# Input loading split into more, earlier pieces for the layer-norm statistics, and an early square root on the Scalar engine

A Trainium2 kernel in raw Bass, reviewed for correctness before it was run.

## The reference

~~~python
import numpy as np
import jax
import jax.numpy as jnp
def _softmax(x, axis=-1):
    return jax.nn.softmax(x, axis=axis)
def _gelu(x):
    return jax.nn.gelu(x, approximate=True)
def _silu(x):
    return jax.nn.silu(x)
def _sigmoid(x):
    return jax.nn.sigmoid(x)
def _layernorm(x, axis=-1, eps=1e-05):
    m = jnp.mean(x, axis=axis, keepdims=True)
    v = jnp.var(x, axis=axis, keepdims=True)
    return (x - m) / jnp.sqrt(v + eps)
def _scatter_add(tgt, idx, src, axis=0):
    return tgt.at[idx].add(src)
def _segment_sum(src, seg, n):
    return jax.ops.segment_sum(src, seg, n)
kernel_name = 'mk_gnn_preln_d1_gnn_r8_425aab'
def setup_inputs(seed: int=0):
    np.random.seed(seed)
    _w = jnp.asarray
    def _rec_inputs():
        import jax
        import jax.numpy as jnp
        _gk = jax.random.key(seed)
        x = -0.000202 + 1 * jax.random.normal(jax.random.fold_in(_gk, 1), (12500, 128), jnp.float32)
        _s = jax.random.randint(jax.random.fold_in(_gk, 2), (100000,), 0, 12500, jnp.int32)
        _d = jax.random.randint(jax.random.fold_in(_gk, 3), (100000,), 0, 12500, jnp.int32)
        _loop = jnp.arange(12500, dtype=jnp.int32)
        src = jnp.concatenate([_s, _d, _loop])
        dst = jnp.concatenate([_d, _s, _loop])
        _o = jnp.argsort(dst, stable=True)
        src = src[_o]
        dst = dst[_o]
        edge_attr_16 = 0.000254156 + 0.999948 * jax.random.normal(jax.random.fold_in(_gk, 11), (212500, 16), jnp.float32)
        return (x, src, dst, edge_attr_16)
    x, src, dst, edge_attr_16 = _rec_inputs()
    def _L0_gnn_setup():
        import jax, jax.numpy as jnp
        import numpy as np
        N, E = (6250, 100000)
        D, ED, L = (128, 16, 3)
        key = jax.random.key(seed)
        ks = jax.random.split(key, 16)
        inp = {'x': jax.random.normal(ks[0], (N, D), jnp.float32), 'edge_index': jax.random.randint(ks[1], (2, E), 0, N, jnp.int64), 'edge_attr': jax.random.normal(ks[2], (E, ED), jnp.float32), 'enc_w': jax.random.normal(ks[3], (D, D), jnp.float32) / np.sqrt(D), 'enc_b': jnp.zeros((D,), jnp.float32), 'edge_w': jax.random.normal(ks[4], (L, ED, D), jnp.float32) / np.sqrt(ED), 'edge_b': jnp.zeros((L, D), jnp.float32), 'mlp_w1': jax.random.normal(ks[5], (L, D, 2 * D), jnp.float32) / np.sqrt(D), 'mlp_b1': jnp.zeros((L, 2 * D), jnp.float32), 'mlp_w2': jax.random.normal(ks[6], (L, 2 * D, D), jnp.float32) / np.sqrt(2 * D), 'mlp_b2': jnp.zeros((L, D), jnp.float32), 'eps': jnp.zeros((L,), jnp.float32), 'out_w': jax.random.normal(ks[7], (D * (L + 1), D), jnp.float32) / np.sqrt(D * (L + 1)), 'out_b': jnp.zeros((D,), jnp.float32)}
        return inp
    _L0_gnn_all = _L0_gnn_setup()
    _L0_gnn_in = {k: v for k, v in _L0_gnn_all.items() if k in ('enc_w', 'enc_b', 'edge_w', 'edge_b', 'mlp_w1', 'mlp_b1', 'mlp_w2', 'mlp_b2', 'eps', 'out_w', 'out_b')}
    del _L0_gnn_all
    return {'x': x, 'src': src, 'dst': dst, 'edge_attr_16': edge_attr_16, 'L0_gnn_enc_w': _L0_gnn_in['enc_w'], 'L0_gnn_enc_b': _L0_gnn_in['enc_b'], 'L0_gnn_edge_w': _L0_gnn_in['edge_w'], 'L0_gnn_edge_b': _L0_gnn_in['edge_b'], 'L0_gnn_mlp_w1': _L0_gnn_in['mlp_w1'], 'L0_gnn_mlp_b1': _L0_gnn_in['mlp_b1'], 'L0_gnn_mlp_w2': _L0_gnn_in['mlp_w2'], 'L0_gnn_mlp_b2': _L0_gnn_in['mlp_b2'], 'L0_gnn_eps': _L0_gnn_in['eps'], 'L0_gnn_out_w': _L0_gnn_in['out_w'], 'L0_gnn_out_b': _L0_gnn_in['out_b']}
def reference(x, src, dst, edge_attr_16, L0_gnn_enc_w, L0_gnn_enc_b, L0_gnn_edge_w, L0_gnn_edge_b, L0_gnn_mlp_w1, L0_gnn_mlp_b1, L0_gnn_mlp_w2, L0_gnn_mlp_b2, L0_gnn_eps, L0_gnn_out_w, L0_gnn_out_b):
    import jax
    import jax.numpy as jnp
    def _L0_gnn_ref(x, edge_index, edge_attr, enc_w, enc_b, edge_w, edge_b, mlp_w1, mlp_b1, mlp_w2, mlp_b2, eps, out_w, out_b):
        import jax, jax.numpy as jnp
        import numpy as np
        N, E = (6250, 100000)
        D, ED, L = (128, 16, 3)
        src = edge_index[0]
        dst = edge_index[1]
        n_nodes = x.shape[0]
        n_layers = eps.shape[0]
        h = x @ enc_w + enc_b
        h_list = [h]
        for l in range(n_layers):
            e = edge_attr @ edge_w[l] + edge_b[l]
            msg = jax.nn.relu(h_list[l][src] + e)
            agg = jax.ops.segment_sum(msg, dst, num_segments=n_nodes)
            z = (1.0 + eps[l]) * h_list[l] + agg
            z = jax.nn.relu(z @ mlp_w1[l] + mlp_b1[l]) @ mlp_w2[l] + mlp_b2[l]
            h_list.append(jax.nn.relu(z))
        hcat = jnp.concatenate(h_list, axis=1)
        return hcat @ out_w + out_b
    edge_index = jnp.stack([src, dst])
    h = jnp.maximum(_layernorm(x, axis=-1), 0.0)
    x = x + _L0_gnn_ref(h, edge_index, edge_attr_16, L0_gnn_enc_w, L0_gnn_enc_b, L0_gnn_edge_w, L0_gnn_edge_b, L0_gnn_mlp_w1, L0_gnn_mlp_b1, L0_gnn_mlp_w2, L0_gnn_mlp_b2, L0_gnn_eps, L0_gnn_out_w, L0_gnn_out_b)
    return x
_drawn_inputs = setup_inputs
def setup_inputs(seed=0):
    import zlib
    import numpy as np
    out = dict(_drawn_inputs(seed))
    spreads = {'L0_gnn_enc_b': (0.0, 0.1),
     'L0_gnn_edge_b': (0.0, 0.1),
     'L0_gnn_mlp_b1': (0.0, 0.1),
     'L0_gnn_mlp_b2': (0.0, 0.1),
     'L0_gnn_eps': (0.0, 0.1),
     'L0_gnn_out_b': (0.0, 0.1)}
    factors = {}
    for name, (base, spread) in spreads.items():
        noise = np.random.default_rng([zlib.crc32(name.encode()), seed]).standard_normal(out[name].shape)
        drawn = base * np.exp(spread * noise) if base else spread * noise
        out[name] = jnp.asarray(drawn.astype(out[name].dtype))
    for name, factor in factors.items():
        out[name] = (out[name] * factor).astype(out[name].dtype)
    return out
~~~

## The kernel before

This version passed the check below.

~~~python
import concourse.bass as bass
from concourse import mybir
from contextlib import ExitStack
P = 128
D = 128
KE = 16
WIN = 64
TG = 4
GC = 2
CB = 4
TC = TG * GC
GB = GC * CB
GR = 4
UNITS = (4, 3)
TB = sum(UNITS)
def gnn_kernel(nc, x_t, src_t, dst_t, dst_g, ea_t, enc_w, enc_b, edge_w, edge_b, w1, b1, w2, b2,
               eps, out_w, out_b, out):
    f32, i32 = mybir.dt.float32, mybir.dt.int32
    ALU, ACT, AX = mybir.AluOpType, mybir.ActivationFunctionType, mybir.AxisListType
    NT = x_t.shape[1] // D
    NP = NT * P
    NI = NT // TB
    NTE = src_t.shape[1]
    NB = NTE // (TC * CB)
    NCH = NB * CB
    NG = NCH * GC
    L = w1.shape[0]
    HC = w1.shape[2] // D
    UO = (0, UNITS[0])
    PARTS = (0, NI // 4, NI // 2, NI)
    assert NT % TB == 0 and NTE % (TC * CB) == 0 and NG <= P * GR and HC == 2 and NI % 2 == 0
    h_table = nc.dram_tensor("h_table", (2 * NP, D), f32).ap()
    src_l = nc.dram_tensor("src_l", (L, P, NTE), i32).ap()
    h_rows = h_table.rearrange("(t p) d -> p t d", p=P)
    spans_dram = nc.dram_tensor("spans", (2, NG), i32).ap()
    ctx = ExitStack()
    with ctx:
        def sb(name, shape, dt=f32):
            return ctx.enter_context(nc.sbuf_tensor(name, shape, dt))
        def sem(name):
            return ctx.enter_context(nc.semaphore(name))
        def sems(name, n):
            return [sem(f"{name}{i}") for i in range(n)]
        out_acc = sb("out_acc", [P, NT, D])
        agg_t = sb("agg_t", [P, NP + WIN])
        rows = sb("rows", [P, CB, TC, D])
        msg = [sb(f"msg{i}", [P, TG, D]) for i in range(2)]
        onehot = [sb(f"onehot{i}", [P, TG, WIN]) for i in range(2)]
        attr = [sb(f"attr{i}", [KE + 1, TC * P]) for i in range(CB)]
        idx = [sb(f"idx{i}", [P, TC], i32) for i in range(CB)]
        dst_rel = sb("dst_rel", [P, NTE])
        dst_far = sb("dst_far", [P, NTE])
        dst_i = sb("dst_i", [P, NTE], i32)
        dst_n = sb("dst_n", [NG // GR, GR, TG * P], i32)
        lo = sb("lo", [NG // GR, 2, GR])
        span = sb("span", [NG // GR, GR])
        spans_i = sb("spans_i", [NG // GR, 2, GR], i32)
        base_row = sb("base_row", [1, NG], i32)
        far_row = sb("far_row", [1, NG], i32)
        span_row = sb("span_row", [1, NG], i32)
        base_all = sb("base_all", [P, NG], i32)
        span_max = sb("span_max", [1, 1], i32)
        src_i = dst_far[:, :].bitcast(i32)
        later_lo = [sb(f"later_lo{i}", [1, NB]) for i in range(2)]
        ends_i = sb("ends_i", [1, NI], i32)
        ends = sb("ends", [1, NI])
        below = dst_n[0:1, :, :].rearrange("a g e -> a (g e)").bitcast(f32)[:, 0:NB * NI]\
            .rearrange("a (b i) -> a b i", i=NI)
        no_far = sb("no_far", [1, 1])
        stop_f = sb("stop_f", [1, NB])
        node_stop = sb("node_stop", [1, NB + 1], i32)
        extra = sb("extra", [1, 1], i32)
        iota_i = sb("iota_i", [P, WIN], i32)
        iota = sb("iota", [P, WIN])
        ident = sb("ident", [P, P])
        encw = sb("encw", [P, D])
        encb = sb("encb", [P, 1])
        edgew = sb("edgew", [KE + 1, L, D])
        w1s = sb("w1s", [P, HC * D])
        w2s = sb("w2s", [P, HC, D])
        b1s = sb("b1s", [P, L * HC])
        b2s = sb("b2s", [P, L])
        outw = sb("outw", [P, L + 1, D])
        outb = sb("outb", [P, D])
        eps1 = sb("eps1", [P, L + 1])
        lneps = sb("lneps", [P, 1])
        stats = sb("stats", [P, NT, 6])
        mean = sb("mean", [P, NT])
        dif = sb("dif", [P, NT])
        var = sb("var", [P, NT])
        vs = sb("vs", [P, NT])
        std = sb("std", [P, NT])
        rstd = sb("rstd", [P, NT])
        nmr = sb("nmr", [P, NT])
        hn = [sb(f"hn{u}", [P, n, D]) for u, n in enumerate(UNITS)]
        hid = [sb(f"hid{u}", [P, HC, n * P]) for u, n in enumerate(UNITS)]
        h_t = [sb(f"h_t{u}", [P, n * P]) for u, n in enumerate(UNITS)]
        h_n = [sb(f"h_n{u}", [P, n, D]) for u, n in enumerate(UNITS)]
        bank = [ctx.enter_context(nc.psum_tensor(f"bank{i}", [P, 512], f32)) for i in range(8)]
        e_ps, agg_ps = bank[0:2], bank[2:4]
        z_ps, h_ps = bank[4:6], bank[6:8]
        turn_ps, o0_ps = e_ps, agg_ps
        tr_ps, o_ps = z_ps, h_ps
        src_up = rows[:, :, :, :].rearrange("p q t d -> p (q t d)").bitcast(i32)[:, 0:NTE]
        s_par = sem("s_par")
        s_x = sems("s_x", len(PARTS) - 1)
        s_dst = sem("s_dst")
        s_dst_t = sem("s_dst_t")
        s_span = sem("s_span")
        s_sp_out = sem("s_sp_out")
        s_sp_in = sem("s_sp_in")
        s_const = sem("s_const")
        s_cpy = sem("s_cpy")
        s_ready = sem("s_ready")
        s_src = sem("s_src")
        s_src_up = sem("s_src_up")
        s_fill = sem("s_fill")
        s_src_out = sem("s_src_out")
        s_var = sem("s_var")
        s_std = sem("s_std")
        s_stats = sem("s_stats")
        s_norm = sem("s_norm")
        hn_ready = sems("hn_ready", 2)
        hn_turned = sems("hn_turned", 2)
        hn_moved = sems("hn_moved", 2)
        outb_added = sems("outb_added", 2)
        z_done = sems("z_done", 2)
        hid_ready = sems("hid_ready", 2)
        h_done = sems("h_done", 2)
        h_ready = sems("h_ready", 2)
        seeded = sems("seeded", 2)
        tr_done = sems("tr_done", 2)
        o_done = sems("o_done", 2)
        rows_ready = sems("rows_ready", 2)
        stored = sems("stored", 2)
        o_added = sems("o_added", 2)
        s_w = sem("s_w")
        idx_in = sems("idx_in", CB)
        attr_in = sems("attr_in", CB)
        gathered = [sems(f"gathered{q}_", GC) for q in range(CB)]
        e_done = sem("e_done")
        hot = sem("hot")
        summed = sem("summed")
        msg_ready = sem("msg_ready")
        agg_done = sem("agg_done")
        added = sem("added")
        agg_all = sem("agg_all")
        f_next, f_idx, f_attr, f_rows, f_got, f_e, f_hot, f_sum, f_msg, f_agg, f_add, f_shift = (
            sem(n) for n in ("f_next", "f_idx", "f_attr", "f_rows", "f_got", "f_e", "f_hot", "f_sum", "f_msg",
                             "f_agg", "f_add", "f_shift"))
        s_out = sem("s_out")
        s_passed = {eng.engine: sem(f"s_passed_{name}") for name, eng in (
            ("pool", nc.gpsimd), ("act", nc.scalar), ("pe", nc.tensor), ("dve", nc.vector))}
        N_PAR = 9
        block = ctx.enter_context(nc.Block())
        def take(eng, s, n):
            eng.wait_ge(s, n)
            eng.sem_clear(s)
        def wait_apart(eng, s, n):
            eng.wait_ge(s, n)
            eng.sem_inc(s_passed[eng.engine], 1)
        def load_extra(eng):
            eng.wait_ge(s_ready, 1)
            return eng.value_load(extra[0:1, 0:1], min_val=0, max_val=NP // WIN + 1)
        def far_passes(eng, n, one_pass, after=None):
            with eng.If(n > 0):
                with eng.Fori(0, n):
                    one_pass()
                if after:
                    after()
        def nodes_before(eng, b, node_body):
            first = eng.value_load(node_stop[0:1, bass.ds(b, 1)], min_val=0, max_val=NI)
            stop = eng.value_load(node_stop[0:1, bass.ds(b + 1, 1)], min_val=0, max_val=NI)
            with eng.If(first < stop):
                with eng.Fori(first, stop) as i:
                    node_body(i)
        def nodes_left(eng, node_body):
            first = eng.value_load(node_stop[0:1, NB:NB + 1], min_val=0, max_val=NI)
            with eng.If(first < NI):
                with eng.Fori(first, NI) as i:
                    node_body(i)
        @block.sync
        def _(sp):
            def load_x(part):
                t = slice(PARTS[part] * TB, PARTS[part + 1] * TB)
                sp.dma_start(out_acc[:, t, :], x_t[:, t.start * D:t.stop * D].rearrange("p (t d) -> p t d", d=D))\
                  .then_inc(s_x[part], 16)
            load_x(0)
            load_x(1)
            sp.dma_start(encw[:, :], enc_w).then_inc(s_par, 16)
            sp.dma_start(encb[:, :], enc_b).then_inc(s_par, 16)
            sp.dma_start(edgew[0:KE, :, :], edge_w.rearrange("l k n -> k l n")).then_inc(s_par, 16)
            sp.dma_start(edgew[KE:KE + 1, :, :], edge_b.rearrange("(a l) n -> a l n", a=1)).then_inc(s_par, 16)
            sp.dma_start(b1s[:, :], b1).then_inc(s_par, 16)
            sp.dma_start(b2s[:, :], b2).then_inc(s_par, 16)
            sp.dma_start(outw[:, :, :], out_w.rearrange("(l k) n -> k l n", k=D)).then_inc(s_par, 16)
            sp.dma_start(outb[:, :], out_b.partition_broadcast(P)).then_inc(s_par, 16)
            sp.dma_start(eps1[:, 0:L], eps.partition_broadcast(P)).then_inc(s_par, 16)
            load_x(2)
            sp.dma_start(dst_n[:, :, :], dst_g.rearrange("c (g e) -> c g e", g=GR)).then_inc(s_dst, 16)
            sp.dma_start(src_i, src_t).then_inc(s_src, 16)
            sp.dma_start(dst_i[:, :], dst_t).then_inc(s_dst_t, 16)
            for l in range(0, L, 2):
                sp.dma_start(src_l[l, :, :], src_t).then_inc(s_src_out, 16)
            sp.wait_ge(s_span, 1)
            for i in range(2):
                sp.dma_start(spans_dram[i, :].rearrange("(c g) -> c g", g=GR), spans_i[:, i, :])\
                  .then_inc(s_sp_out, 16)
            sp.wait_ge(s_sp_out, 32)
            sp.dma_start(base_row[:, :], spans_dram[0:1, :]).then_inc(s_sp_in, 16)
            sp.dma_start(far_row[:, :], spans_dram[0:1, :]).then_inc(s_sp_in, 16)
            sp.dma_start(span_row[:, :], spans_dram[1:2, :]).then_inc(s_sp_in, 16)
            sp.dma_start(base_all[:, :], spans_dram[0, :].partition_broadcast(P)).then_inc(s_sp_in, 16)
            sp.wait_ge(s_src_up, 1)
            for l in range(1, L, 2):
                sp.dma_start(src_l[l, :, :], src_up).then_inc(s_src_out, 16)
            with sp.Fori(0, NI) as i:
                for u, w in enumerate(UNITS):
                    sp.wait_ge(rows_ready[u], i + 2)
                    sp.dma_start(h_rows[:, bass.ds(i * TB + UO[u], w), :], h_n[u][:, :, :]).then_inc(stored[u], 16)
                sp.dma_start(h_rows[:, bass.ds(i * TB + NT, TB), :],
                             x_t[:, bass.ds(i * (TB * D), TB * D)].rearrange("p (t d) -> p t d", d=D))\
                  .then_inc(s_fill, 16)
            sp.wait_ge(s_const, CB)
            sp.wait_ge(s_src_out, 16 * L)
            with sp.Fori(0, L) as l:
                layer_src = src_l[bass.ds(l, 1), :, :].rearrange("a p t -> (a p) t")
                def far_pass():
                    with sp.Fori(0, NG) as g:
                        take(sp, f_next, 1)
                        sp.dma_start(idx[0][:, 0:TG], layer_src[:, bass.ds(g * TG, TG)]).then_inc(f_idx, 16)
                        sp.dma_start(attr[0][0:KE, 0:TG * P], ea_t[:, bass.ds(g * (TG * P), TG * P)])\
                          .then_inc(f_attr, 16)
                for u in range(2):
                    sp.wait_ge(h_ready[u], l * NI + (NI + 1))
                sp.dma_start(w1s[:, :], w1[bass.ds(l, 1), :, :].rearrange("a k n -> (a k) n")).then_inc(s_w, 16)
                sp.dma_start(w2s[:, :, :], w2[bass.ds(l, 1), :, :].rearrange("a (c p) n -> (a p) c n", p=D))\
                  .then_inc(s_w, 16)
                with sp.Fori(0, NB) as b:
                    n = l * NB + b
                    for q in range(CB):
                        c = b * CB + q
                        sp.wait_ge(summed, n * GB + (q + 1) * GC)
                        sp.dma_start(idx[q][:, :], layer_src[:, bass.ds(c * TC, TC)]).then_inc(idx_in[q], 16)
                        sp.dma_start(attr[q][0:KE, :], ea_t[:, bass.ds(c * (TC * P), TC * P)])\
                          .then_inc(attr_in[q], 16)
                far_passes(sp, load_extra(sp), far_pass)
            with sp.Fori(0, NI) as i:
                for u, w in enumerate(UNITS):
                    tile = i * TB + UO[u]
                    sp.wait_ge(o_added[u], i + (L * NI + 2))
                    sp.dma_start(out[:, bass.ds(tile * D, w * D)].rearrange("p (t d) -> p t d", d=D),
                                 out_acc[:, bass.ds(tile, w), :]).then_inc(s_out, 16)
            sp.wait_ge(s_out, 16 * 2 * NI)
        @block.gpsimd
        def _(g):
            for q in range(CB):
                g.memset(attr[q][:, :], 1.0).then_inc(s_const, 1)
            g.memset(ident[:, :], 0.0).then_inc(s_const, 1)
            g.iota(iota_i[:, :], pattern=[[1, WIN]], base=0, channel_multiplier=0).then_inc(s_const, 1)
            g.wait_ge(s_const, CB + 2)
            g.affine_select(out=ident[:, :], in_=ident[:, :], compare_op=ALU.not_equal, fill=1.0, base=0,
                            pattern=[[-1, P]], channel_multiplier=1).then_inc(s_const, 1)
            g.iota(ends_i[:, :], pattern=[[TB * P, NI]], base=TB * P, channel_multiplier=0).then_inc(s_const, 1)
            g.memset(node_stop[:, 0:1], 0.0).then_inc(s_const, 1)
            g.memset(agg_t[:, NP:NP + WIN], 0.0).then_inc(s_const, 1)
            g.memset(eps1[:, L:L + 1], 0.0).then_inc(s_const, 1)
            g.memset(lneps[:, :], 1e-5).then_inc(s_const, 1)
            for u in range(2):
                g.sem_inc(stored[u], 16)
            g.wait_ge(s_src, 16)
            g.tensor_scalar(src_up, src_i, float(NP), None, ALU.add).then_inc(s_src_up, 1)
            g.wait_ge(s_par, 16 * N_PAR)
            with g.Fori(0, NI) as i:
                for u, w in enumerate(UNITS):
                    acc = out_acc[:, bass.ds(i * TB + UO[u], w), :]
                    g.wait_ge(hn_ready[u], i + 1)
                    g.tensor_tensor(acc, acc, outb[:, :].unsqueeze(1).broadcast_to([P, w, D]), ALU.add)\
                     .then_inc(outb_added[u], 1)
            g.wait_ge(s_fill, 16 * NI)
            def gather(dst, index):
                return g.indirect_dma_start(dst, None, h_table, bass.IndirectOffsetOnAxis(ap=index, axis=0))
            def far_pass():
                with g.Fori(0, NG):
                    take(g, f_idx, 16)
                    for j in range(TG):
                        gather(rows[:, 0, j, :], idx[0][:, j:j + 1]).then_inc(f_rows, 16)
                    g.wait_ge(f_rows, 16 * TG)
                    g.inc_swdge_sem([f_rows], [16 * TG], mode="sub")
                    g.sem_inc(f_got, 1)
            with g.Fori(0, L) as l:
                for u in range(2):
                    g.wait_ge(stored[u], l * (NI * 16) + (NI + 1) * 16)
                g.sem_inc(s_passed[g.engine], 1)
                with g.Fori(0, NB) as b:
                    n = l * NB + b
                    for q in range(CB):
                        g.wait_ge(idx_in[q], n * 16 + 16)
                        wait_apart(g, msg_ready, n * GB + (q + 1) * GC)
                        for k in range(GC):
                            for j in range(TG):
                                t = k * TG + j
                                gather(rows[:, q, t, :], idx[q][:, t:t + 1]).then_inc(gathered[q][k], 16)
                far_passes(g, load_extra(g), far_pass)
        @block.scalar
        def _(act):
            act.sem_inc(msg_ready, GB)
            for u in range(2):
                act.sem_inc(hid_ready[u], HC)
                act.sem_inc(h_ready[u], 1)
            act.wait_ge(s_const, CB + 8)
            act.wait_ge(s_par, 16 * N_PAR)
            def store(u, i, n, ph):
                act.wait_ge(rows_ready[u], n + 2)
                act.dma_start(h_rows[:, bass.ds(ph % 2 * NT + i * TB + UO[u], UNITS[u]), :], h_n[u][:, :, :])\
                   .then_inc(stored[u], 16)
            def take_h(u, n, func, bias):
                act.wait_ge(h_done[u], n + 1)
                act.wait_ge(o_done[u], n + 1)
                wait_apart(act, seeded[u], n + 1)
                nc.scalar.activation(h_t[u][:, :], h_ps[u][:, 0:UNITS[u] * P], func, bias=bias)\
                  .then_inc(h_ready[u], 1)
            def normalise(i):
                for u, w in enumerate(UNITS):
                    act.wait_ge(hn_turned[u], i + 1)
                    for j in range(w):
                        t = i * TB + (UO[u] + j)
                        last = nc.scalar.activation(
                            hn[u][:, j:j + 1, :], out_acc[:, bass.ds(t, 1), :], ACT.Relu,
                            bias=nmr[:, bass.ds(t, 1)], scale=rstd[:, bass.ds(t, 1)])
                    last.then_inc(hn_ready[u], 1)
            def take_h0(i):
                for u in range(2):
                    take_h(u, i, ACT.Identity, encb[:, 0:1])
            act.wait_ge(s_var, 1)
            nc.scalar.activation(std[:, :], var[:, :], ACT.Sqrt, bias=lneps[:, 0:1]).then_inc(s_std, 1)
            act.wait_ge(s_norm, 1)
            normalise(0)
            with act.Fori(0, NI - 1) as i:
                normalise(i + 1)
                take_h0(i)
            take_h0(NI - 1)
            def far_pass():
                with act.Fori(0, NG):
                    take(act, f_sum, 1)
                    nc.scalar.activation(msg[0][:, :, :], rows[:, 0, 0:TG, :], ACT.Relu).then_inc(f_msg, 1)
            n_far = load_extra(act)
            with act.Fori(0, L) as l:
                def node_body(i):
                    n = l * NI + i
                    for u, w in enumerate(UNITS):
                        for c in range(HC):
                            wait_apart(act, z_done[u], n * HC + (c + 1))
                            nc.scalar.activation(hid[u][:, c, :], z_ps[c][:, 0:w * P], ACT.Relu,
                                                 bias=b1s[:, bass.ds(l * HC + c, 1)]).then_inc(hid_ready[u], 1)
                    for u in range(2):
                        take_h(u, n + NI, ACT.Relu, b2s[:, bass.ds(l, 1)])
                    for u in range(2):
                        store(u, i, n + NI, l + 1)
                with act.Fori(0, NB) as b:
                    nodes_before(act, b, node_body)
                    n = l * NB + b
                    for k in range(GB):
                        q, t = k // GC, k % GC * TG
                        act.wait_ge(summed, n * GB + (k + 1 + GB))
                        act.wait_ge(agg_done, n * GB + (k + 1))
                        nc.scalar.activation(msg[k % 2][:, :, :], rows[:, q, t:t + TG, :], ACT.Relu)\
                          .then_inc(msg_ready, 1)
                far_passes(act, n_far, far_pass)
                nodes_left(act, node_body)
            for u in range(2):
                act.wait_ge(stored[u], (L + 1) * NI * 16 + 16)
        @block.tensor
        def _(pe):
            pe.sem_inc(agg_done, 2)
            for u in range(2):
                pe.sem_inc(o_done[u], 1)
                pe.sem_inc(hn_turned[u], 1)
            pe.wait_ge(s_const, CB + 8)
            pe.wait_ge(s_par, 16 * N_PAR)
            def publish(n, ph, o_ps, wait_o):
                for u, w in enumerate(UNITS):
                    pe.wait_ge(h_ready[u], n + 2)
                    pe.wait_ge(rows_ready[u], n + 1)
                    for j in range(w):
                        last = nc.tensor.transpose(tr_ps[u][:, j * P:(j + 1) * P], h_t[u][:, j * P:(j + 1) * P],
                                                   ident[:, :])
                    last.then_inc(tr_done[u], 1)
                for u, w in enumerate(UNITS):
                    if wait_o:
                        pe.wait_ge(o_added[u], n + 1)
                    for j in range(w):
                        last = nc.tensor.matmul(o_ps[u][:, j * P:(j + 1) * P], h_t[u][:, j * P:(j + 1) * P],
                                                outw[:, bass.ds(ph, 1), :].rearrange("p a n -> p (a n)"),
                                                start=True, stop=True)
                    last.then_inc(o_done[u], 1)
            def turn(i):
                for u, w in enumerate(UNITS):
                    pe.wait_ge(hn_ready[u], i + 1)
                    pe.wait_ge(hn_moved[u], i + 1)
                    for j in range(w):
                        last = nc.tensor.transpose(turn_ps[u][:, j * P:(j + 1) * P], hn[u][:, j, :], ident[:, :])
                    last.then_inc(hn_turned[u], 1)
            def encode(i):
                for u, w in enumerate(UNITS):
                    pe.wait_ge(hn_moved[u], i + 2)
                    pe.wait_ge(h_ready[u], i + 1)
                    nc.tensor.matmul(h_ps[u][:, 0:w * P], encw[:, :], hid[u][:, 0, :], start=True, stop=True)\
                      .then_inc(h_done[u], 1)
            turn(0)
            with pe.Fori(0, NI - 1) as i:
                encode(i)
                turn(i + 1)
                publish(i, 0, o0_ps, True)
            encode(NI - 1)
            publish(NI - 1, 0, o0_ps, True)
            def edge_terms(dst, cols, l):
                for j in range(TG):
                    last = nc.tensor.matmul(dst[:, j * D:(j + 1) * D], cols[:, j * P:(j + 1) * P],
                                            edgew[:, bass.ds(l, 1), :].rearrange("p a n -> p (a n)"),
                                            start=True, stop=True)
                return last
            def window_sums(dst, m, hot_m):
                for j in range(TG):
                    last = nc.tensor.matmul(dst[:, 0:WIN], m[:, j, :], hot_m[:, j, :],
                                            start=(j == 0), stop=(j == TG - 1))
                return last
            n_far = load_extra(pe)
            with pe.Fori(0, L) as l:
                def far_pass():
                    with pe.Fori(0, NG):
                        take(pe, f_attr, 16)
                        edge_terms(e_ps[0], attr[0], l).then_inc(f_e, 1)
                        take(pe, f_hot, 1)
                        take(pe, f_msg, 1)
                        window_sums(agg_ps[0], msg[0], onehot[0]).then_inc(f_agg, 1)
                def node_body(i):
                    n = l * NI + i
                    for u, w in enumerate(UNITS):
                        cols = agg_t[:, bass.ds((i * TB + UO[u]) * P, w * P)]
                        for c in range(HC):
                            if u == 0:
                                pe.wait_ge(rows_ready[c], n + (NI + 1))
                            else:
                                pe.wait_ge(hid_ready[0], n * HC + (c + 1 + HC))
                            nc.tensor.matmul(z_ps[c][:, 0:w * P], w1s[:, c * D:(c + 1) * D], cols,
                                             start=True, stop=True).then_inc(z_done[u], 1)
                    for u, w in enumerate(UNITS):
                        pe.wait_ge(o_added[u], n + (NI + 1))
                        for c in range(HC):
                            pe.wait_ge(hid_ready[u], n * HC + (c + 1 + HC))
                            last = nc.tensor.matmul(h_ps[u][:, 0:w * P], w2s[:, c, :], hid[u][:, c, :],
                                                    start=(c == 0), stop=(c == HC - 1))
                        last.then_inc(h_done[u], 1)
                    publish(n + NI, l + 1, o_ps, False)
                def node_body_between(i, adds):
                    wait_apart(pe, added, adds)
                    node_body(i)
                wait_apart(pe, s_w, l * 32 + 32)
                with pe.Fori(0, NB) as b:
                    n = l * NB + b
                    nodes_before(pe, b, lambda i: node_body_between(i, n * GB + 2))
                    def sums(k):
                        pe.wait_ge(msg_ready, n * GB + (k + 1 + GB))
                        pe.wait_ge(hot, n * GB + (k + 1))
                        pe.wait_ge(added, n * GB + (k + 1))
                        window_sums(agg_ps[k % 2], msg[k % 2], onehot[k % 2]).then_inc(agg_done, 1)
                    for k in range(GB):
                        q, t = k // GC, k % GC * TG
                        if k % GC == 0:
                            wait_apart(pe, attr_in[q], n * 16 + 16)
                        wait_apart(pe, summed, n * GB + (k + GB - 1))
                        edge_terms(e_ps[k % 2], attr[q][:, t * P:(t + TG) * P], l).then_inc(e_done, 1)
                        if k:
                            sums(k - 1)
                    sums(GB - 1)
                far_passes(pe, n_far, far_pass)
                wait_apart(pe, agg_all, l + 1)
                nodes_left(pe, node_body)
        @block.vector
        def _(dve):
            dve.sem_inc(summed, GB)
            dve.sem_inc(added, 2)
            for u in range(2):
                dve.sem_inc(hn_moved[u], 1)
                dve.sem_inc(seeded[u], 1)
                dve.sem_inc(rows_ready[u], 1)
                dve.sem_inc(o_added[u], 1)
            v = nc.vector
            step = [0]
            def own(ins):
                step[0] += 1
                ins.then_inc(s_cpy, 1)
                dve.wait_ge(s_cpy, step[0])
            for part in range(len(PARTS) - 1):
                dve.wait_ge(s_x[part], 16)
                for t in range(PARTS[part] * TB, PARTS[part + 1] * TB):
                    v.bn_stats(stats[:, t, :], out_acc[:, t, :]).then_inc(s_stats, 1)
            dve.wait_ge(s_stats, NT)
            own(v.tensor_tensor(dif[:, :], stats[:, :, 1], stats[:, :, 4], ALU.subtract))
            own(v.tensor_tensor(dif[:, :], dif[:, :], dif[:, :], ALU.mult))
            own(v.tensor_tensor(vs[:, :], stats[:, :, 2], stats[:, :, 5], ALU.add))
            own(v.tensor_scalar(vs[:, :], vs[:, :], 1.0 / D, None, ALU.mult))
            v.scalar_tensor_tensor(out=var[:, :], in0=dif[:, :], scalar=0.25, in1=vs[:, :], op0=ALU.mult,
                                   op1=ALU.add).then_inc(s_var, 1)
            own(v.tensor_tensor(mean[:, :], stats[:, :, 1], stats[:, :, 4], ALU.add))
            dve.wait_ge(s_std, 1)
            own(v.reciprocal(rstd[:, :], std[:, :]))
            v.scalar_tensor_tensor(out=nmr[:, :], in0=mean[:, :], scalar=-0.5, in1=rstd[:, :], op0=ALU.mult,
                                   op1=ALU.mult).then_inc(s_norm, 1)
            def publish(i, n, ph, o_ps, first=False):
                for u, w in enumerate(UNITS):
                    dve.wait_ge(tr_done[u], n + 1)
                    dve.wait_ge(stored[u], n * 16 + 16)
                    v.tensor_copy(h_n[u][:, :, :], tr_ps[u][:, 0:w * P].rearrange("p (t d) -> p t d", d=D))\
                     .then_inc(rows_ready[u], 1)
                for u, w in enumerate(UNITS):
                    v.tensor_scalar(agg_t[:, bass.ds((i * TB + UO[u]) * P, w * P)], h_t[u][:, :],
                                    eps1[:, bass.ds(ph, 1)], None, ALU.mult).then_inc(seeded[u], 1)
                for u, w in enumerate(UNITS):
                    dve.wait_ge(o_done[u], n + 2)
                    if first:
                        dve.wait_ge(outb_added[u], n + 1)
                    acc = out_acc[:, bass.ds(i * TB + UO[u], w), :]
                    v.tensor_tensor(acc, o_ps[u][:, 0:w * P].rearrange("p (t d) -> p t d", d=D), acc, ALU.add)\
                     .then_inc(o_added[u], 1)
            def move_turned(i):
                for u, w in enumerate(UNITS):
                    dve.wait_ge(hn_turned[u], i + 2)
                    v.tensor_copy(hid[u][:, 0, :], turn_ps[u][:, 0:w * P]).then_inc(hn_moved[u], 1)
            dve.wait_ge(s_dst, 16)
            v.tensor_reduce(lo[:, 0, :], dst_n[:, :, :], AX.X, ALU.min).then_inc(s_cpy, 1)
            move_turned(0)
            v.tensor_reduce(lo[:, 1, :], dst_n[:, :, :], AX.X, ALU.max).then_inc(s_cpy, 1)
            step[0] += 2
            dve.wait_ge(s_cpy, step[0])
            own(v.tensor_tensor(span[:, :], lo[:, 1, :], lo[:, 0, :], ALU.subtract))
            own(v.tensor_copy(spans_i[:, 0, :], lo[:, 0, :]))
            v.tensor_copy(spans_i[:, 1, :], span[:, :]).then_inc(s_span, 1)
            dve.wait_ge(s_const, CB + 8)
            dve.wait_ge(s_par, 16 * N_PAR)
            own(v.tensor_scalar(eps1[:, :], eps1[:, :], 1.0, None, ALU.add))
            with dve.Fori(0, NI - 1) as i:
                move_turned(i + 1)
                publish(i, i, 0, o0_ps, first=True)
            publish(NI - 1, NI - 1, 0, o0_ps, first=True)
            own(v.tensor_copy(iota[:, :], iota_i[:, :]))
            own(v.tensor_copy(ends[:, :], ends_i[:, :]))
            dve.wait_ge(s_sp_in, 64)
            dve.wait_ge(s_dst_t, 16)
            own(v.tensor_tensor(dst_rel[:, :].rearrange("p (g t) -> p g t", t=TG),
                                dst_i[:, :].rearrange("p (g t) -> p g t", t=TG),
                                base_all[:, :].unsqueeze(2).broadcast_to([P, NG, TG]), ALU.subtract))
            own(v.tensor_copy(dst_far[:, :], dst_rel[:, :]))
            own(v.tensor_reduce(span_max[:, :], span_row[:, :], AX.X, ALU.max))
            own(v.tensor_single_scalar(extra[:, :], span_max[:, :], WIN.bit_length() - 1, ALU.arith_shift_right))
            cur = 0
            own(v.tensor_reduce(later_lo[cur][:, :], base_row[:, :].rearrange("a (b g) -> a b g", g=GB), AX.X, ALU.min))
            reach = 1
            while reach < NB:
                own(v.tensor_tensor(later_lo[1 - cur][:, 0:NB - reach], later_lo[cur][:, 0:NB - reach],
                                    later_lo[cur][:, reach:NB], ALU.min))
                own(v.tensor_copy(later_lo[1 - cur][:, NB - reach:NB], later_lo[cur][:, NB - reach:NB]))
                cur, reach = 1 - cur, 2 * reach
            own(v.tensor_tensor(below, later_lo[cur][:, :].unsqueeze(2).broadcast_to([1, NB, NI]),
                                ends[:, :].unsqueeze(1).broadcast_to([1, NB, NI]), ALU.is_ge))
            own(v.tensor_reduce(stop_f[:, :], below, AX.X, ALU.add))
            own(v.tensor_scalar(no_far[:, :], extra[:, :], 0.0, None, ALU.is_equal))
            own(v.tensor_scalar(node_stop[:, 1:NB + 1], stop_f[:, :], no_far[:, 0:1], None, ALU.mult))
            dve.sem_inc(s_ready, 1)
            def one_hot(dst, rel, g):
                return v.tensor_tensor(dst[:, :, :], iota[:, :].unsqueeze(1).broadcast_to([P, TG, WIN]),
                                       rel[:, bass.ds(g * TG, TG)].unsqueeze(2).broadcast_to([P, TG, WIN]),
                                       ALU.is_equal)
            def load_base(table, g):
                return dve.value_load(table[0:1, bass.ds(g, 1)], min_val=0, max_val=NP)
            def add_window(base, ps):
                cols = agg_t[:, bass.ds(base, WIN)]
                return v.tensor_tensor(cols, ps[:, 0:WIN], cols, ALU.add)
            def far_pass():
                v.tensor_scalar(dst_far[:, :], dst_far[:, :], float(WIN), None, ALU.subtract).then_inc(f_shift, 1)
                v.tensor_scalar(far_row[:, :], far_row[:, :], float(WIN), float(NP), ALU.add, ALU.min)\
                 .then_inc(f_shift, 1)
                take(dve, f_shift, 2)
                with dve.Fori(0, NG) as g:
                    dve.sem_inc(f_next, 1)
                    one_hot(onehot[0], dst_far, g).then_inc(f_hot, 1)
                    take(dve, f_e, 1)
                    take(dve, f_got, 1)
                    v.tensor_tensor(rows[:, 0, 0:TG, :], e_ps[0][:, :].rearrange("p (t d) -> p t d", d=D),
                                    rows[:, 0, 0:TG, :], ALU.add).then_inc(f_sum, 1)
                    base = load_base(far_row, g)
                    take(dve, f_agg, 1)
                    add_window(base, agg_ps[0]).then_inc(f_add, 1)
                    take(dve, f_add, 1)
            def windows_back():
                v.tensor_copy(dst_far[:, :], dst_rel[:, :]).then_inc(f_shift, 1)
                v.tensor_copy(far_row[:, :], base_row[:, :]).then_inc(f_shift, 1)
                take(dve, f_shift, 2)
            n_far = load_extra(dve)
            with dve.Fori(0, L) as l:
                for u in range(2):
                    wait_apart(dve, seeded[u], l * NI + (NI + 1))
                def node_body(i):
                    publish(i, l * NI + i + NI, l + 1, o_ps)
                with dve.Fori(0, NB) as b:
                    nodes_before(dve, b, node_body)
                    n = l * NB + b
                    def accumulate(k):
                        base = load_base(base_row, b * GB + k)
                        dve.wait_ge(agg_done, n * GB + (k + 3))
                        dve.wait_ge(added, n * GB + (k + 2))
                        add_window(base, agg_ps[k % 2]).then_inc(added, 1)
                    for k in range(GB):
                        q, t = k // GC, k % GC * TG
                        dve.wait_ge(agg_done, n * GB + (k + 1))
                        one_hot(onehot[k % 2], dst_rel, b * GB + k).then_inc(hot, 1)
                        dve.wait_ge(e_done, n * GB + (k + 1))
                        dve.wait_ge(gathered[q][k % GC], n * (16 * TG) + 16 * TG)
                        part = rows[:, q, t:t + TG, :]
                        v.tensor_tensor(part, e_ps[k % 2][:, :].rearrange("p (t d) -> p t d", d=D), part, ALU.add)\
                         .then_inc(summed, 1)
                        if k:
                            accumulate(k - 1)
                    accumulate(GB - 1)
                wait_apart(dve, added, l * NG + (NG + 2))
                far_passes(dve, n_far, far_pass, windows_back)
                dve.sem_inc(agg_all, 1)
                nodes_left(dve, node_body)
def _layout(a, tiles_up_to):
    import numpy as np
    n = a.shape[0]
    rows = -(-n // (P * tiles_up_to)) * P * tiles_up_to
    padded = np.zeros((rows, *a.shape[1:]), a.dtype)
    padded[:n] = a
    return np.ascontiguousarray(np.moveaxis(padded.reshape(-1, P, *a.shape[1:]), 0, 1)).reshape(P, -1)
def kernel(x, src, dst, edge_attr_16, L0_gnn_enc_w, L0_gnn_enc_b, L0_gnn_edge_w, L0_gnn_edge_b, L0_gnn_mlp_w1,
           L0_gnn_mlp_b1, L0_gnn_mlp_w2, L0_gnn_mlp_b2, L0_gnn_eps, L0_gnn_out_w, L0_gnn_out_b):
    import numpy as np
    import concourse.bacc as bacc
    from concourse.bass_utils import run_bass_kernel_spmd
    x, src, dst, ea = (np.asarray(a) for a in (x, src, dst, edge_attr_16))
    n, e = x.shape[0], src.shape[0]
    ep = -(-e // (P * TC * CB)) * P * TC * CB
    dst_p = np.full(ep, n, dst.dtype)
    dst_p[:e] = dst
    ea_p = np.zeros((KE, ep), ea.dtype)
    ea_p[:, :e] = ea.T
    arrays = {
        "x_t": _layout(x, TB),
        "src_t": _layout(src, TC * CB),
        "dst_t": _layout(dst_p, TC * CB),
        "dst_g": dst_p.reshape(-1, P * TG * GR),
        "ea_t": ea_p,
        "enc_w": np.asarray(L0_gnn_enc_w),
        "enc_b": np.asarray(L0_gnn_enc_b).reshape(D, 1),
        "edge_w": np.asarray(L0_gnn_edge_w),
        "edge_b": np.asarray(L0_gnn_edge_b),
        "w1": np.asarray(L0_gnn_mlp_w1),
        "b1": np.ascontiguousarray(np.asarray(L0_gnn_mlp_b1).reshape(-1, D).T),
        "w2": np.asarray(L0_gnn_mlp_w2),
        "b2": np.ascontiguousarray(np.asarray(L0_gnn_mlp_b2).T),
        "eps": np.asarray(L0_gnn_eps),
        "out_w": np.asarray(L0_gnn_out_w),
        "out_b": np.asarray(L0_gnn_out_b),
    }
    nc = bacc.Bacc("TRN2", target_bir_lowering=False, num_devices=1)
    args = {k: nc.dram_tensor(k, a.shape, mybir.dt.from_np(a.dtype), kind="ExternalInput").ap()
            for k, a in arrays.items()}
    args["out"] = nc.dram_tensor("out", arrays["x_t"].shape, mybir.dt.float32, kind="ExternalOutput").ap()
    gnn_kernel(nc, **args)
    r = run_bass_kernel_spmd(nc, [arrays], core_ids=[0])
    got = r.results[0]["out"].reshape(P, -1, D)
    return np.moveaxis(got, 1, 0).reshape(-1, D)[:n]
~~~

## The change

The start of the kernel waits for the node features and then for a square root, so the change shortens both waits. All feature loads are issued ahead of the parameter loads, in pieces of two iterations each, so that `bn_stats` can follow the data closely. A small `Sqrt` activation into a scratch column runs as soon as the constants are ready. This brings in the activation table while the statistics are still being computed.

~~~diff
--- before.py
+++ after.py
@@ -26,9 +26,9 @@
     NG = NCH * GC
     L = w1.shape[0]
     HC = w1.shape[2] // D
     UO = (0, UNITS[0])
-    PARTS = (0, NI // 4, NI // 2, NI)
+    PARTS = (*range(0, NI, 2), NI)
     assert NT % TB == 0 and NTE % (TC * CB) == 0 and NG <= P * GR and HC == 2 and NI % 2 == 0
     h_table = nc.dram_tensor("h_table", (2 * NP, D), f32).ap()
     src_l = nc.dram_tensor("src_l", (L, P, NTE), i32).ap()
     h_rows = h_table.rearrange("(t p) d -> p t d", p=P)
@@ -83,8 +83,9 @@
         outw = sb("outw", [P, L + 1, D])
         outb = sb("outb", [P, D])
         eps1 = sb("eps1", [P, L + 1])
         lneps = sb("lneps", [P, 1])
+        first_root = sb("first_root", [P, 1])
         stats = sb("stats", [P, NT, 6])
         mean = sb("mean", [P, NT])
         dif = sb("dif", [P, NT])
         var = sb("var", [P, NT])
@@ -180,14 +181,12 @@
                 with eng.Fori(first, NI) as i:
                     node_body(i)
         @block.sync
         def _(sp):
-            def load_x(part):
+            for part in range(len(PARTS) - 1):
                 t = slice(PARTS[part] * TB, PARTS[part + 1] * TB)
                 sp.dma_start(out_acc[:, t, :], x_t[:, t.start * D:t.stop * D].rearrange("p (t d) -> p t d", d=D))\
                   .then_inc(s_x[part], 16)
-            load_x(0)
-            load_x(1)
             sp.dma_start(encw[:, :], enc_w).then_inc(s_par, 16)
             sp.dma_start(encb[:, :], enc_b).then_inc(s_par, 16)
             sp.dma_start(edgew[0:KE, :, :], edge_w.rearrange("l k n -> k l n")).then_inc(s_par, 16)
             sp.dma_start(edgew[KE:KE + 1, :, :], edge_b.rearrange("(a l) n -> a l n", a=1)).then_inc(s_par, 16)
@@ -195,9 +194,8 @@
             sp.dma_start(b2s[:, :], b2).then_inc(s_par, 16)
             sp.dma_start(outw[:, :, :], out_w.rearrange("(l k) n -> k l n", k=D)).then_inc(s_par, 16)
             sp.dma_start(outb[:, :], out_b.partition_broadcast(P)).then_inc(s_par, 16)
             sp.dma_start(eps1[:, 0:L], eps.partition_broadcast(P)).then_inc(s_par, 16)
-            load_x(2)
             sp.dma_start(dst_n[:, :, :], dst_g.rearrange("c (g e) -> c g e", g=GR)).then_inc(s_dst, 16)
             sp.dma_start(src_i, src_t).then_inc(s_src, 16)
             sp.dma_start(dst_i[:, :], dst_t).then_inc(s_dst_t, 16)
             for l in range(0, L, 2):
@@ -308,8 +306,9 @@
             for u in range(2):
                 act.sem_inc(hid_ready[u], HC)
                 act.sem_inc(h_ready[u], 1)
             act.wait_ge(s_const, CB + 8)
+            nc.scalar.activation(first_root[:, :], lneps[:, :], ACT.Sqrt, bias=lneps[:, 0:1])
             act.wait_ge(s_par, 16 * N_PAR)
             def store(u, i, n, ph):
                 act.wait_ge(rows_ready[u], n + 2)
                 act.dma_start(h_rows[:, bass.ds(ph % 2 * NT + i * TB + UO[u], UNITS[u]), :], h_n[u][:, :, :])\
~~~

## The check

The check is the build for the chip, then a run in the instruction-level simulator with its race detector on. The run must end, and the outputs must be finite and agree with the reference within bounds. The ways it can end:

A. it passes
B. a data race: two accesses to the same memory (SBUF, PSUM or DRAM) that nothing orders, a PSUM bank conflict among them
C. a semaphore race: a wait that different increments can meet, or an increment or clear that is not ordered with a wait and can change what the wait sees
D. deadlock or hang: instructions wait on each other for ever, whether the build finds the cycle, the simulator stops, or the run times out
E. NaN or inf turns up in an output or on the way
F. wrong values: finite, but they differ from the reference by more than the check allows
G. a read of memory that was never written or still holds another tile's data, or an access out of bounds
H. the build refuses the kernel: no space, an operand or instruction that the hardware rules do not allow, or a check of the builder such as low-precision accumulation
I. the chip stops the program with an error

## The review, before the run

**Sizes.** `_layout(x, 7)` pads 12500 rows to 14·896 = 12544, so NT = 98 and NI = 14. The edges pad to 212992, so NTE = 1664, NB = 52 and NG = 416.

**Coverage of the pieces.** `PARTS = (*range(0, NI, 2), NI)` gives (0, 2, 4, 6, 8, 10, 12, 14). That is seven pieces of 14 tiles each, with no gap, overlap or empty piece. The loader and the `bn_stats` loop index the same tuple, and `s_x` is sized `len(PARTS) - 1` = 7. Each piece has its own semaphore, which gets one increment of 16 and one wait for 16, so no partial DMA count can satisfy another piece's wait. `s_stats` still receives 98 increments against `dve.wait_ge(s_stats, NT)`.

**Ordering on `out_acc`.** The seven DMAs write disjoint column ranges. DVE waits for each `s_x[part]` before reading that piece, and has passed all seven before `s_var` and `s_norm`. The Scalar engine reads `out_acc` only after `act.wait_ge(s_norm, 1)`. GpSimd adds `outb` only after `hn_ready`, and DVE's later adds wait for `outb_added`. Moving the last piece ahead of the parameter loads removes no edge, because none of these waits relied on queue order.

**Parameters.** Nine DMAs still increment `s_par`, matching `N_PAR = 9`. All four compute engines wait for the full 144. The parameters now arrive later, but SP issues these loads without waiting on any engine, so no cycle forms.

**The early activation.** It reads `lneps` as both input and bias, and writes `first_root`. The writer of `lneps` is `g.memset(lneps[:, :], 1e-5).then_inc(s_const, 1)`. The increments of `s_const` count as follows:
- 4 `attr` memsets and the `ident` memset make 5.
- `iota_i` makes 6, `affine_select` 7 and `ends_i` 8.
- `node_stop` makes 9, the `agg_t` tail 10, `eps1` 11 and `lneps` 12.

The wait is `act.wait_ge(s_const, CB + 8)`, which is 12, so every constant has landed, `lneps` included. Nothing writes `lneps` afterwards.

`first_root` has its own allocation, is written once and is read by nobody. The missing `then_inc` therefore leaves no access unordered. Operands are [128, 1] fp32 and the result is sqrt(2e-5), which is finite. The same function with the same bias operand was already accepted for `std`.

**Activation tables.** The first function on this engine was already `Sqrt` and still is, followed by `Relu` and `Identity`. The Trainium skill's page "ScalarE: Activation LUTs" says cheap functions are carried in every table set, with a load placed before activations that need one. The early call moves the load forward without changing any function's result.

**Space.** A tally of all SBUF tensors comes to about 206.3 thousand bytes per partition. The largest are `out_acc` at 50176, `agg_t` at 50432, and `rows` and the four `attr` buffers at 16384 each. The Trainium skill's page "SBUF — State Buffer" puts usable space near 208 KiB (212992 bytes). The new 4-byte column fits even with padding. PSUM use is unchanged.

**Semaphores.** Named semaphores go from 89 to 93, against the 256 on the core, of which some are reserved.

**DMA shapes.** Each piece is 128 partitions of 7168 contiguous bytes, smaller than the earlier pieces. SP now issues 21 DMAs before its first wait instead of 17.

**Python scoping.** `t` and `part` are now locals of the SP function. Later code there uses `t` only inside rearrange strings.

**Numerics.** `bn_stats` still runs per 128-wide tile with the same formulas. Padded zero rows still get a finite 1/sqrt(1e-5).

The place that deserves the least trust is the early activation, because it runs ahead of the `s_par` wait and signals nobody. Its only dependency is `lneps`, which the count of 12 covers. The layer loops, far passes and node publishing are untouched.

Chances: A 95%, B 1%, C 1%, D 1%, E 0.3%, F 0.4%, G 0.3%, H 0.9%, I 0.1%.

Forecast: A

## The result

The version passed the check.

## An earlier try

An earlier version of this change failed with a data race:

~~~text
RaceCondition: Single-core race (core 0)
WRITE(std) without proper synchronization with prior op WRITE(std) which is Activation instruction #1, but this WRITE is only synchronized with Activation instructions through #0.
Prior Instruction I-549 : ACT Activation wait:S[s_const]>=12 out=[dt.float32@std_set:[[98, 128], [1, 1]]] in=[dt.float32@lneps_set:[[1, 128], [1, 1]], dt.float32@lneps_set:[[1, 128], [1, 1]], 1, 0] func=ActivationFunctionType.Sqrt 
Current Instruction I-552 : ACT Activation wait:S[s_var]>=1 out=[dt.float32@std_set:[[98, 128], [1, 98]]] in=[dt.float32@var_set:[[98, 128], [1, 98]], dt.float32@lneps_set:[[1, 128], [1, 1]], 1, 0] func=ActivationFunctionType.Sqrt  update:S[s_std]++1
~~~

From that version to this one:

~~~diff
--- before.py
+++ after.py
@@ -84,6 +84,7 @@
         outb = sb("outb", [P, D])
         eps1 = sb("eps1", [P, L + 1])
         lneps = sb("lneps", [P, 1])
+        first_root = sb("first_root", [P, 1])
         stats = sb("stats", [P, NT, 6])
         mean = sb("mean", [P, NT])
         dif = sb("dif", [P, NT])
@@ -306,7 +307,7 @@
                 act.sem_inc(hid_ready[u], HC)
                 act.sem_inc(h_ready[u], 1)
             act.wait_ge(s_const, CB + 8)
-            nc.scalar.activation(std[:, 0:1], lneps[:, :], ACT.Sqrt, bias=lneps[:, 0:1])
+            nc.scalar.activation(first_root[:, :], lneps[:, :], ACT.Sqrt, bias=lneps[:, 0:1])
             act.wait_ge(s_par, 16 * N_PAR)
             def store(u, i, n, ph):
                 act.wait_ge(rows_ready[u], n + 2)
~~~

## Which parts matter

Each of these was run through the same check:

- the change without its part at lines 30 to 30 (from `PARTS = (0, NI // 4, NI // 2, NI)`) of the kernel before: passed the check
- the change without its part at lines 184 to 184 (from `def load_x(part):`) of the kernel before: deadlocked ("DeadlockException: Deadlock detected! / simulate(): machine quiescent with 18 timeline(s) still parked — deadlock: /   core 0 I-1024: parked on SemWait { wait: SyncWait { sync_type: semaphore, id: 124, ant_name: Some("hn_ready0"), wait_mode: sem_ge_imm, wait_value: Some(1), wait_reg: None }, receive_overhead_ns: 12 }")

## Why

The change passes because each place it touches keeps its own ordering edge or needs none.

**The early square root.** It runs after `act.wait_ge(s_const, CB + 8)`. With CB = 4 this is a wait for 12, as the tool text of the earlier try also shows (`wait:S[s_const]>=12`). The twelfth and last increment is `g.memset(lneps[:, :], 1e-5).then_inc(s_const, 1)`, so `lneps`, its only input, is written, and nothing writes it later. Its result goes to `first_root`, a separate allocation that nothing else reads or writes. The instruction carries no `then_inc`, and none is needed.

The earlier try decides this point. There the same instruction wrote `std[:, 0:1]`. The later `activation(std[:, :], var[:, :], ACT.Sqrt, ...)` waits only for `s_var`, which DVE raises without waiting for the early activation. The detector reported the two writes of `std` as unordered, although both sit in the Scalar engine's own instruction stream. The diff to the passing version adds `first_root` and changes the destination to it, and nothing else. Program order on one engine was therefore not accepted as order between two overlapping writes. A completion increment and a wait between them should also have served (not run).

**The pieces of `x`.** `PARTS` becomes (0, 2, 4, 6, 8, 10, 12, 14) for NI = 14. The SP loop, the semaphore list `s_x = sems("s_x", len(PARTS) - 1)` and the DVE loop all take their count from this tuple. There are seven loads, seven semaphores and seven waits for 16. Each semaphore has one DMA, so increments of one piece cannot meet another's wait. The 98 `bn_stats` still feed `dve.wait_ge(s_stats, NT)`.

The run with the old `PARTS` also passed. The finer split is thus not needed for correctness, and the new loop works with three pieces as well.

**The loads themselves.** The run without the part at `def load_x(part):` deadlocked. Read against the diff, that variant keeps the function while the calls to it are removed, so no `x` load is issued. DVE's first wait is then `dve.wait_ge(s_x[part], 16)` for part 0, and nothing meets it. The statistics never run and `s_var` is never raised. The Scalar engine stops at `act.wait_ge(s_var, 1)`, which precedes `normalise(0)`, the first place that increments `hn_ready`.

The tensor engine's first wait for `hn_ready` is in `turn(0)`. The printed wait, `hn_ready0` with immediate 1, fits that line. This is a chain that ends at a missing DMA, not a cycle of waits.

**Order of issue.** The parameter loads now come after all of `x`. Nine of them still increment `s_par`, against waits for `16 * N_PAR`. SP reaches its first wait, `sp.wait_ge(s_span, 1)`, only after it has issued them all. The first accesses to `out_acc` after the loads are gated by `s_x`, `s_norm`, `hn_ready` and `outb_added`, none of which depends on where in SP's queue a load was placed.

**Not settled.** No run shows whether the earlier try would have produced wrong numbers. No time is shown, so neither the gain from smaller pieces nor that from the early `Sqrt` is established. The text of the variants with a part left out is not printed, so the account of the deadlock rests on reading the diff.

## On a chip

A simulator pass does not show that the early `Sqrt` really moves the table load off the critical path on a chip. The Trainium skill's page "ScalarE: Activation LUTs" gives about 2.66 µs for a switch of table sets and says the compiler back end places the loads. Nothing shown measures this kernel on a chip.

## The review in hindsight

The forecast was right. The step that decided it was the pair of checks on the early activation: the count of twelve `s_const` increments up to `lneps`, and the remark that `first_root` "has its own allocation, is written once and is read by nobody. The missing `then_inc` therefore leaves no access unordered." The earlier try confirms that this was the place to look, because the same unsignalled instruction raced once its destination was `std`.

The piece-by-piece check of `PARTS`, `s_x` and the two loops is supported too: the new loop passed with seven pieces and with three. The review also named the early activation as the place that deserved the least trust. It did not say what a shared destination would have done, but the code it reviewed had none.

## What to carry to other kernels

When an instruction is added only for a side effect such as an early table load, give its result a buffer that nothing else touches, or signal its completion and wait for it before that buffer is used again. Check its inputs too: they must be written before it starts and not overwritten while it may still be reading them. Two overlapping writes on one engine, with no wait for the first one's completion between them, were reported as a race here even though they stood in program order. When loads are split or moved, check that the issuing loop, the semaphore list and the waiting loop all take their count from one place, because a wait whose load is never issued stalls every engine behind it.
